# A change to a kernel

A Trainium2 kernel in raw Bass. Each change is traced through the code before it is run; then its result is given, and at the end why.

## The inputs

From the reference program:

~~~python
kernel_name = 'mk_decoder_preln_d1_seqx_r4_457c2c'
~~~

The reference program's inputs, by name, type and shape:

~~~text
x: float32 [4, 512, 512]
itok_BxS_13_99985: int32 [4, 512]
ctx_2048: float32 [4, 512, 512]
L0_attn_w_qkv: float32 [512, 6144]
L0_attn_w_gates: float32 [512, 16]
L0_attn_w_out: float32 [2048, 512]
L0_ffn_gate_w: float32 [8, 512]
L0_ffn_expert_gate: float32 [8, 352, 512]
L0_ffn_expert_up: float32 [8, 352, 512]
L0_ffn_expert_down: float32 [8, 512, 352]
L0_ffn_shared_gate: float32 [704, 512]
L0_ffn_shared_up: float32 [704, 512]
L0_ffn_shared_down: float32 [512, 704]
~~~

## The kernel

This version passes the check below. Parts that the changes do not touch are left out, as marked.

~~~python
from contextlib import ExitStack
import concourse.bass as bass
from concourse import mybir
F32 = mybir.dt.float32
F32R = mybir.dt.float32r
ALU = mybir.AluOpType
ACT = mybir.ActivationFunctionType
P = 128
BATCH, SEQ, D = 4, 512, 512
T = BATCH * SEQ
KC = D // P
TILES = T // P
# ... lines 13 to 18 left out
BLOCK = 32
POFF = {0: 0, 1: SEQ, 3: 2 * SEQ - P, 2: 2 * SEQ}
# ... lines 21 to 30 left out
EXPERTS, TOPK, INNER = 8, 2, 352
SHARED = 2 * INNER
ETILES = TOPK * T // P + EXPERTS - 1
ETABLE = ETILES + ETILES % 2
# ... lines 35 to 38 left out
CT_COLS = TOKEN_EXPERTS * KC * D
SH_COLS, SH_REST = D, SHARED - D
SH_WIDTH = 2 * D + -(-(2 * SH_REST + EXPERTS) // 64) * 64
SH_UP_COLS, SH_DOWN_COLS = KC * SH_WIDTH, SC * D
UP, DOWN = KC * 2 * INNER, IC * D
EXP_AT = CT_COLS + SH_UP_COLS + SH_DOWN_COLS
PRE_JOBS, PRE_JOB = 34, 1536
PRE_COLS = PRE_JOBS * PRE_JOB
assert PRE_COLS >= EXP_AT + EXPERTS * (UP + DOWN)
def build(nc, x, token_ids, wqk_in, wv_in, wgates, wo_in, pre, out):
    with ExitStack() as ctx:
# ... lines 50 to 52 left out
        class Region:
            def __init__(self, start):
                self.at = start
            def __call__(self, name, shape, dt=F32):
                size = 4
                for n in shape[1:]:
                    size *= n
                if dt == F32R:
                    self.at += (OPERANDS - self.at) % OPERAND_ALIGN
                t = nc.alloc_sbuf_tensor_at(name, shape, dt, offset=self.at)
                self.at += -(-size // ALIGN) * ALIGN
                return t
        def sem(name):
            return ctx.enter_context(nc.semaphore(name))
        bank = [ctx.enter_context(nc.psum_tensor(f"bank{i}", [P, 512], F32)) for i in range(8)]
        sb = Region(SBUF0)
        resid = sb("resid", [P, TILES, D])
        ident = sb("ident", [P, P])
        earlier = sb("earlier", [P, P])
        ones = sb("ones", [P, P])
        neghalf = sb("neghalf", [P, TB])
        iota = sb("iota", [P, P])
        token = sb("token", [P, TOPK, TILES])
        spare = sb("spare", [P, 1])
        stats = sb("stats", [P, TB, 6])
        meanvar = sb("meanvar", [P, TB, 2])
        vareps = sb("vareps", [P, TB])
        rstd = sb("rstd", [P, TB])
        ids = sb("ids", [P, TILES], I32)
        slot_x = sb("slot_x", [P, TILES], U32)
        expert_x = sb("expert_x", [P, XTILES], I32)
        rows_at = sb.at
        rows = sb("rows", [P, TB, D])
        xT_odd = Region(rows_at)("xT_odd", [P, 2, KC, P], F32R)
        first_region = sb.at
        store = sb("store", [P, TOKEN_EXPERTS, 2, KC, D], F32R)
        ct_hi, ct_lo = store[:, :, 0], store[:, :, 1]
        xnT = [(store[:, at, 0], store[:, at, 1]) for at in (0, 2)]
        wv = store[:, 3]
        wv_hi, wv_lo = wv[:, 0], wv[:, 1]
        sb = Region(first_region)
        x3_late = sb("x3_late", [P, PT, D])
        routing_at = sb.at
        weights_at = first_region + 4 * TILES * D
        sb = Region(weights_at)
        expert_w = sb("expert_w", [P, 2, 2 * (UP + DOWN)], F32R)
        second_region = weights_at + 4 * 2 * (UP + DOWN)
        sb = Region(second_region)
        sh_up_hi = sb("sh_up_hi", [P, KC, SH_WIDTH], F32R)
        sh_up_lo = sb("sh_up_lo", [P, KC, SH_WIDTH], F32R)
        sh_down_hi = sb("sh_down_hi", [P, SC, D], F32R)
        sh_down_lo = sb("sh_down_lo", [P, SC, D], F32R)
        raw_at = sb.at
        x3_early = sb("x3_early", [P, PT, D])
        xT_hi = sb("xT_hi", [P, KC, P], F32R)
        xT_lo = sb("xT_lo", [P, KC, P], F32R)
        act_sb = sb("act_sb", [P, SHARED])
        aT_hi = sb("aT_hi", [P, SC, P], F32R)
        aT_lo = sb("aT_lo", [P, SC, P], F32R)
        assert sb.at <= nc.sbuf_usable_end
        early_acts = Region(raw_at)("early_acts", [P, LATE_FROM - 1 - EARLY_FROM, SHARED])
        mid_acts = Region(weights_at)("mid_acts", [P, EARLY_FROM - FULL_STEPS, SHARED])
        sb = Region(second_region + 4 * 2 * (UP + DOWN))
        aT_hi_late = sb("aT_hi_late", [P, SC, P], F32R)
        aT_lo_late = sb("aT_lo_late", [P, SC, P], F32R)
        assert sb.at <= second_region + 4 * 2 * KC * SH_WIDTH
        sb = Region(first_region)
        late_acts = sb("late_acts", [P, LATE, SHARED])
        aT_hi_odd = sb("aT_hi_odd", [P, SC, P], F32R)
        aT_lo_odd = sb("aT_lo_odd", [P, SC, P], F32R)
        assert sb.at <= routing_at
        sb = Region(second_region)
# ... lines 125 to 130 stand in the diff
                self.region = sb = Region(at)
                self.chosen, self.running, self.ahead, self.places, self.above, self.restart = (
                    sb(f"{name}_{n}", [P, NE]) for n in ("chosen", "running", "ahead", "places", "above", "restart"))
                self.tile_of = sb(f"{name}_tile_of", [P, ETILES, EXPERTS - 1])
                self.tile_f = sb(f"{name}_tile_f", [P, ETILES])
                self.slot_f = sb(f"{name}_slot_f", [P, TILES])
                self.full, self.upto, self.base = (sb(f"{name}_{n}", [P, EXPERTS]) for n in ("full", "upto", "base"))
        by_router = Routing("by_router", routing_at)
        sb = by_router.region
        logits = sb("logits", [P, NE])
        choice = [sb(f"choice{c}", [P, NE]) for c in range(TOPK)]
        best = sb("best", [P, TILES, 8])
        best_at = sb("best_at", [P, TILES, 8], U32)
        best_f = sb("best_f", [P, TILES, TOPK])
        odd_f = sb("odd_f", [P, ETILES])
        share = sb("share", [P, TOPK, TILES])
        share_hi = sb("share_hi", [P, TOPK, TILES], F32R)
        share_lo = sb("share_lo", [P, TOPK, TILES])
        slot_e = sb("slot_e", [P, TOPK, TILES], U32)
        slot_bits = sb("slot_bits", [P, 2, TOPK * TILES], U32)
        slot_at = sb("slot_at", [P, 2, TOPK * TILES])
        ids_f = sb("ids_f", [P, 2, ETILES])
        weights_e = sb("weights_e", [P, ETILES])
        row_max = sb("row_max", [P, TILES])
        row_sum = sb("row_sum", [P, TILES])
        ids_e = sb("ids_e", [P, ETILES], U32)
        expert_e = sb("expert_e", [P, ETILES], I32)
        loads_e = sb("loads_e", [P, ETILES], I32)
        place_e = sb("place_e", [P, ETILES], I32)
        expert_end = sb("expert_end", [P, EXPERTS], I32)
        assert sb.at <= weights_at
        def x3(t):
            return x3_early[:, t, :] if t < PT else x3_late[:, t - PT, :]
        sb = Region(second_region)
        xn = rows
        causal = sb("causal", [P, 2, P])
        gate_den = sb("gate_den", [P, TILES, HEADS])
        denom = sb("denom", [P, TB])
        factor = sb("factor", [P, 2, TB])
        wqk = sb("wqk", [P, 2, 2, KC, DH], F32R)
        wqk_hi, wqk_lo = wqk[:, :, 0], wqk[:, :, 1]
        wo = sb("wo", [P, 2, 2, D], F32R)
        wo_hi, wo_lo = wo[:, :, 0], wo[:, :, 1]
        o_hi = sb("o_hi", [P, 2, SEQ], F32R)
        o_lo = sb("o_lo", [P, 2, SEQ], F32R)
        q = sb("q", [P, 2, SEQ], F32R)
        q_hi, q_lo = q[:, 0, :], q[:, 1, :]
        k_hi, k_lo = (sb(n, [P, SEQ], F32R) for n in ("k_hi", "k_lo"))
        by_id = Routing("by_id", sb.at)
        ids_ge = by_id.region("ids_ge", [P, TOKEN_EXPERTS + 1, TILES])
        class_len, class_end, class_base = (by_id.region(f"class_{n}", [P, CLASSES]) for n in ("len", "end", "base"))
        whole, past_first, past_second, step_first, step_second = (
            by_id.region(n, [P, TOKEN_EXPERTS]) for n in ("whole", "past_first", "past_second", "step_first", "step_second"))
        class_of = by_id.region("class_of", [P, XTILES, CLASSES - 1])
        xrows = sb("xrows", [P, TB, D])
        assert by_id.region.at <= sb.at
# ... lines 187 to 189 left out
        assert sb.at <= raw_at
        v_odd = sb("v_odd", [P, 2, TB, D], F32R)
# ... lines 192 to 195 left out
        pre_at = sb.at
        wv_raw = sb("wv_raw", [P, KC, D])
        wqk_raw = sb("wqk_raw", [P, 2, KC, DH])
        wo_raw = sb("wo_raw", [P, D])
        sb_pre = Region(pre_at)
        pre_raw = sb_pre("pre_raw", [P, PRE_JOB])
        pre_split = sb_pre("pre_split", [P, 2, PRE_JOB], F32R)
        assert sb_pre.at <= nc.sbuf_usable_end
        zeros = sb("zeros", [P, D])
        assert sb.at <= nc.sbuf_usable_end
        wqk_parts = nc.dram_tensor("wqk_parts", (HEADS, 2, P, 2 * KC * DH), F32, kind="Internal").ap()
        wo_parts = nc.dram_tensor("wo_parts", (HEADS, P, 2 * D), F32, kind="Internal").ap()
        wv_parts = nc.dram_tensor("wv_parts", (GROUPS, P, 2 * KC * D), F32, kind="Internal").ap()
        pre_parts = nc.dram_tensor("pre_parts", (P, 2, PRE_COLS), F32, kind="Internal").ap()
        xn_rows = nc.dram_tensor("xn_rows", (T, D), F32, kind="Internal").ap()
        xs = nc.dram_tensor("xs", (XTILES * P, D), F32, kind="Internal").ap()
        xs_out = nc.dram_tensor("xs_out", (XTILES * P, D), F32, kind="Internal").ap()
        x3_rows = nc.dram_tensor("x3_rows", (T + P, D), F32, kind="Internal").ap()
# ... lines 214 to 225 left out
        up_loaded down_loaded
        """ + " ".join(f"{ph}_{n}" for ph in "xse" for n in ("xT_ready", "xT_hi", "xT_lo", "up", "silu", "act", "aT_ready", "aT_hi", "aT_lo", "y", "y_out"))
        names += " " + " ".join(f"{n}{j}" for n in ("x_row", "e_row", "x_y_stored") for j in range(2))
        S = {n: sem(n) for n in names.split()}
        scat = [S[f"scat{i}"] for i in range(TB)]
        gath = [S[f"gath{i}"] for i in range(PT)]
        XT, AT, YB, X_LAST = 4, 5, 7, 6
        XT_DVE = 6
        NSUMS = SEQ // BLOCK * (P // BLOCK) * TB
        sums = bank[6][:, 0:NSUMS].rearrange("p (c a j) -> p c a j", a=P // BLOCK, j=TB)
        totals = bank[6][0:BLOCK, NSUMS:NSUMS + SEQ // BLOCK]
        FIRST_ROUTED = 12
        ZTILES = 4
        NCH = {"x": KC, "s": SC, "e": IC}
        SH_BANKS = ((0, SH_COLS), (SH_COLS, SH_COLS), (2 * SH_COLS, 2 * SH_REST + EXPERTS))
        ACT_PARTS = ((0, SH_COLS), (SH_COLS, SHARED))
        HALVES = {"x": 1, "s": 2, "e": 1}
        WIDTH = {"x": D, "s": INNER, "e": INNER}
        NSTEPS = {"x": XTILES, "s": TILES, "e": ETILES}
        def chunk(ph, c):
            total = HALVES[ph] * WIDTH[ph]
            return c * P, min(P, total - c * P)
        def by_twos(engine, step, start, stop):
            if start % 2:
                step(start // 2, 1)
                start += 1
            with engine.Fori(start // 2, stop // 2) as i:
                step(i, 0)
                step(i, 1)
            if stop % 2:
                step(stop // 2, 0)
        def by_fours(engine, step, start, stop):
            first, end = -(-start // 4), stop // 4
            for g in range(start, 4 * first):
                step(g // 4, g % 4)
            with engine.Fori(first, end) as i:
                for j in range(4):
                    step(i, j)
            for g in range(4 * end, stop):
                step(g // 4, g % 4)
        TURNED_FROM = 4
        TAIL_BANKS = ((0, 1, 2, 3), (1, 2, 3, 1))
        X_FIRST, LAST_AT = 7, 3
        HALVES_BANK = 1
        def third_bank(u):
            return 7 if u + 2 <= U - TB else 0
        FIRST_BANKS = (2, 3, 4, 6)
        FIRST_GROUPS = ((0, 2), (2, 3), (3, 4))
        FIRST_V = (0, 1, 5, 7)
        WARM = 24
        LN_LAST = 2 * BATCH + len(FIRST_GROUPS) - 1
        WG_LO = 32
        LN_X, LN_IN = 2, 5
        XN_TURN = LN_IN + 5
        def v_tile(u):
            return u + TB - 1 if 1 <= u <= U - TB else None
# ... lines 282 to 288 stand in the diff
            of = XT_DVE if ph == "e" and by_dve(g) else XT
            return bank[of][:, :].rearrange("p (k n) -> p k n", k=KC)
        LAST_PARTS = ((0, SEQ), (SEQ, SEQ), (2 * SEQ, 2 * P))
        PRE_SLOTS = [u for u in range(HEADS + 2, U) if u % TB != 1][:PRE_JOBS]
        CT_JOBS = -(-CT_COLS // PRE_JOB)
        def pre_job(u):
            return PRE_SLOTS.index(u) if u in PRE_SLOTS else None
        def xnT_slot(u):
            b, h = divmod(u, HEADS)
            t = h - XN_TURN
            return TB * (b + 1) + t if b + 1 < BATCH and 0 <= t < TB else None
        def gates_slot(u):
            b, h = divmod(u, HEADS)
            return b + 1 if b + 1 < BATCH and h == XN_TURN + TB else None
        block = ctx.enter_context(nc.Block())
        xv = x.rearrange("(t p) d -> p t d", p=P)
        ov = out[0:T].rearrange("(t p) d -> p t d", p=P)
        def triple(out_ap, a_hi, a_lo, b_hi, b_lo, first, last):
            nc.tensor.matmul(out_ap, a_hi, b_hi, start=first, stop=False)
            nc.tensor.matmul(out_ap, a_hi, b_lo, start=False, stop=False)
            return nc.tensor.matmul(out_ap, a_lo, b_hi, start=False, stop=last)
        QUADS = P // BLOCK
        def every(row, k):
            return row.rearrange("p (m k) -> p k m", k=KC)[:, k, :]
        def load_turned(tile, source, done):
            for r in range(QUADS):
                nc.sync.dma_start(tile[r * BLOCK:(r + 1) * BLOCK, :].rearrange("x (a q) -> x a q", a=QUADS),
                                  source[:, r * P:(r + 1) * P].rearrange("(a x) q -> x a q", x=BLOCK)).then_inc(done, 16)
        def plain(split):
            return split.bitcast(F32)
        def act_of(t):
            if t < FULL_STEPS or t == TILES - 1:
                return act_sb[:, :]
            if t < EARLY_FROM:
                return mid_acts[:, t - FULL_STEPS, :]
            if t < LATE_FROM - 1:
                return early_acts[:, t - EARLY_FROM, :]
            if t == LATE_FROM - 1:
                return rows[:, 2:4, :].rearrange("p a d -> p (a d)")[:, 0:SHARED]
            return late_acts[:, t - LATE_FROM, :]
        PLACES = [*range(LATE_FROM), TILES - 1, *range(LATE_FROM, TILES - 1)]
        LATE_AT = TILES - LATE
        LATE_BANKS = (3, 0, 1)
        def odd(n):
            return FULL_STEPS <= n < LATE_AT and (n - FULL_STEPS) % 2
        def aT_of(n):
            if n == LATE_AT + 1:
                return aT_hi_late, aT_lo_late
            return (aT_hi_odd, aT_lo_odd) if odd(n) or n >= LATE_AT else (aT_hi, aT_lo)
        def aT_s(n, c0, c1):
            pair = (2, 6) if n >= LATE_AT else (0, 1) if odd(n) else (AT, AT + 1)
            return bank[pair[c0 // KC]][:, c0 % KC * P:(c0 % KC + c1 - c0) * P].rearrange("p (c n) -> p c n", n=P)
        def xT_of(t):
            return (xT_odd[:, 0], xT_odd[:, 1]) if t % 2 else (xT_hi[:, :, :], xT_lo[:, :, :])
        LN_GROUPS = ((0,), (1, 2, 3)) + tuple(tuple(range(TB * b, TB * b + TB)) for b in range(1, BATCH))
        HALF = P // 2
# ... lines 345 to 356 left out
        def _(sp):
# ... lines 358 to 370 left out
            def load_ct(e):
                sp.dma_start(plain(store[:, e, :, :, :].rearrange("p l k n -> p l (k n)")), pre_parts[:, :, e * KC * D:(e + 1) * KC * D]).then_inc(S["ct_loaded"], 16)
# ... lines 373 to 396 left out
            def fill(rows_of, done, at, tiles):
                sp.dma_start(rows_of.rearrange("(t p) d -> p t d", p=P)[:, at:at + tiles, :],
                             zeros[:, :].unsqueeze(1).to_broadcast([P, tiles, D])).then_inc(S[done], 16)
# ... lines 400 to 405 left out
            fills = [(xs, "zero_filled_x", at) for at in range(0, XTILES, ZTILES)]
            sp.wait_ge(S["zeros_ready"], 1)
            for u in range(U):
# ... lines 409 to 456 left out
                if 2 <= u < 2 + len(fills):
                    rows_of, done, at = fills[u - 2]
                    fill(rows_of, done, at, min(ZTILES, rows_of.shape[0] // P - at))
                if u == 2 + len(fills):
                    for rows_of in (x3_rows, out):
# ... lines 462 to 473 left out
            def load_row(ph, source, g, j):
                load_turned(rows[:, j, :], source[bass.ds(g * P, P)], S[f"{ph}_row{j}"])
            def load_plain(ph, source, g, j):
                sp.dma_start(rows[:, j, :], source[g * P:(g + 1) * P]).then_inc(S[f"{ph}_row{j}"], 16)
            def store_y(ph, target, g, j):
                sp.wait_ge(S[f"{ph}_y_out"], g + 1)
                sp.dma_start(target[bass.ds(g * P, P)], rows[:, 2 + j, :]).then_inc(S[f"{ph}_y_stored{j}"], 16)
# ... lines 481 to 505 left out
            def store_x3(t):
                sp.wait_ge(S["x3_ready"], t + 1)
                sp.dma_start(x3_rows[t * P:(t + 1) * P], x3(t)).then_inc(S[f"x3_stored{t % 2}"], 16)
            def turn_x3(t):
                sp.wait_ge(S[f"x3_stored{t % 2}"], 16 * (t // 2) + 16)
                load_turned(x3(t), x3_rows[t * P:(t + 1) * P], S[f"x3_turned{t % 2}"])
            def load_expert(e):
                at = EXP_AT + e * (UP + DOWN)
                if e == 2:
                    sp.wait_ge(S["route_e_done"], 1)
                if e >= 2:
                    tiles_before = sp.value_load(expert_end[0:1, e - 2:e - 1], min_val=1, max_val=ETILES)
                for part, used, lo, n in (("up", "e_up", 0, UP), ("down", "e_aT_ready", UP, DOWN)):
                    if e:
                        sp.wait_ge(S[f"{part}_loaded"], 16 * e)
                    if e >= 2:
                        sp.wait_ge(S[used], tiles_before + (used == "e_aT_ready"))
                    sp.dma_start(plain(expert_w[:, e % 2, 2 * lo:2 * lo + 2 * n].rearrange("p (l n) -> p l n", l=2)),
                                 pre_parts[:, :, at + lo:at + lo + n]).then_inc(S[f"{part}_loaded"], 16)
# ... lines 525 to 553 left out
            sp.wait_ge(S["e_added"], 16 * ETILES)
# ... lines 555 to 561 left out
        def _(pool):
# ... lines 563 to 597 left out
            nc.gpsimd.iota(token[:, :, :], [[0, TOPK], [P, TILES]], base=1, channel_multiplier=1, allow_small_or_imprecise_dtypes=True).then_inc(S["zeros_ready"], 1)
# ... lines 599 to 610 left out
            def scatter_x(b, i):
                pool.wait_ge(S["xr_ready"], TB * b + i + 1)
                nc.gpsimd.indirect_dma_start(xs, bass.IndirectOffsetOnAxis(slot_x[:, TB * b + i:TB * b + i + 1], 0), xrows[:, i, :], None).then_inc(scat[i], 16)
# ... lines 614 to 628 left out
                if pre_job(u) is not None:
                    low_pre(pre_job(u))
                if b and LN_X + 3 <= h < LN_X + 5:
                    if b == 1 and h == LN_X + 3:
                        pool.wait_ge(S["zero_filled_x"], 16 * -(-XTILES // ZTILES))
                        pool.wait_ge(S["route_x_done"], 1)
                    for i in range(2 * (h - LN_X - 3), 2 * (h - LN_X - 3) + 2):
                        scatter_x(b - 1, i)
                if b and h == LN_X + 1 or b + 1 < BATCH and h == LN_IN + 1:
                    rsqrt(ln)
                    ln += 1
            last = U - 1
            pool.wait_ge(S["exp_done"], last + 1)
            nc.gpsimd.tensor_tensor(probs[:, 0:P], probs[:, 0:P], causal[:, 0, :], ALU.mult).then_inc(S["masked"], 1)
            rsqrt(ln)
            for i in range(TB):
                scatter_x(BATCH - 1, i)
            pool.wait_ge(S["y_added"], U * TB)
            for i in range(TB):
                pool.wait_ge(scat[i], 16 * BATCH)
            pieces = [(to[:, k:k + n, :], part, first + k * to.shape[2]) for to, part, first, n in (
                (sh_up_hi, 0, CT_COLS, 1), (sh_up_lo, 1, CT_COLS, 1),
                (sh_down_hi, 0, CT_COLS + SH_UP_COLS, SC // 2), (sh_down_lo, 1, CT_COLS + SH_UP_COLS, SC // 2)) for k in range(0, to.shape[1], n)]
            pool.wait_ge(S["pre_stored"], 16 * PRE_JOBS)
            for n, (to, part, first) in enumerate(pieces):
                pool.wait_ge(S["x_xT_ready"], n + 7)
                flat = plain(to.rearrange("p k n -> p (k n)"))
                half = flat.shape[1] // 2
                for at in (0, half):
                    nc.gpsimd.dma_start(flat[:, at:at + half], pre_parts[:, part, first + at:first + at + half]).then_inc(S["sh_loaded"], 16)
            def gather_x(t):
                if t >= 2:
                    pool.wait_ge(gath[(t - 2) % PT], 16 * ((t - 2) // PT) + 16)
                tiles = XEARLY if t < PT else XTILES
                nc.gpsimd.indirect_dma_start(x3(t), None, xs_out[0:tiles * P, :], bass.IndirectOffsetOnAxis(slot_x[:, t:t + 1], 0)).then_inc(gath[t % PT], 16)
            pool.wait_ge(S["sh_loaded"], 16 * SH_PIECES)
            nc.gpsimd.memset(plain(sh_down_lo[0:HALF, SC - 1, :]), 0.0).then_inc(S["sh_zeroed"], 1)
            for j in range(2):
                pool.wait_ge(S[f"x_y_stored{j}"], 16 * len(range(j, XEARLY, 2)))
            for t in range(TB):
                gather_x(t)
            rsqrt(LN_LAST)
            for t in range(TB, PT - 1):
                gather_x(t)
            rsqrt(LN_LAST + 1)
            gather_x(PT - 1)
            for j in range(2):
                pool.wait_ge(S[f"x_y_stored{j}"], 16 * len(range(j, XTILES, 2)))
            gather_x(PT)
            rsqrt(LN_LAST + 2)
            for t in range(PT + 1, TILES):
                gather_x(t)
            for k in range(3, len(LN_GROUPS)):
                rsqrt(LN_LAST + k)
            def gather(g):
                if g < 2:
# ... lines 685 to 693 stand in the diff
                    pool.wait_ge(S["e_added"], 16 * g)
                nc.gpsimd.indirect_dma_start(out, bass.IndirectOffsetOnAxis(ids_e[:, g:g + 1], 0), x3_early[:, g % E_ROWS, :], None, compute_op=ALU.add).then_inc(S["e_added"], 16)
            pool.wait_ge(S["spare_filled"], 32)
# ... lines 697 to 708 stand in the diff
            def high_v(g, k):
                if g == 0:
                    act.wait_ge(S[f"wv_first{k}"], 16)
                else:
                    act.wait_ge(S["wv_loaded"], 16 * g)
                    act.wait_ge(S["vt_ready"], TB * g)
                    act.wait_ge(S["wv_stored"], 16 * g)
                nc.scalar.activation(wv_hi[:, k, :], wv_raw[:, k, :], ACT.Copy).then_inc(S["wv_hi_done"], 1)
            def high_qk(v, c):
                act.wait_ge(S["wqk_loaded"], 16 * v + 16)
                if v:
                    act.wait_ge(S["k_ready" if c else "q_ready"], v)
                    act.wait_ge(S["wqk_stored"], 16 * v)
                nc.scalar.activation(wqk_hi[:, c, :, :], wqk_raw[:, c, :, :], ACT.Copy).then_inc(S["wqk_hi_done"], 1)
            def high_wo(w):
                act.wait_ge(S["wo_loaded"], 16 * w + 16)
                if w >= 2:
                    act.wait_ge(S["y_ready"], TB * (w - 1))
                    act.wait_ge(S["wo_stored"], 16 * w)
                nc.scalar.activation(wo_hi[:, w % 2, :], wo_raw[:, :], ACT.Copy).then_inc(S["wo_hi_done"], 1)
            def high_pre(j):
                act.wait_ge(S["pre_loaded"], 16 * j + 16)
                if j:
                    act.wait_ge(S["pre_stored"], 16 * j)
                nc.scalar.activation(pre_split[:, 0, :], pre_raw[:, :], ACT.Copy).then_inc(S["pre_hi"], 1)
            def xnT_high(t, of):
                b, i = divmod(t, TB)
                act.wait_ge(S["xnT_ready"], t + 1)
                if b >= 2:
                    act.wait_ge(S["k_ready"], HEADS * (b - 1))
                nc.scalar.activation(xnT[b % 2][0][:, :, i * P:i * P + P], bank[of][:, :].rearrange("p (k n) -> p k n", k=KC), ACT.Copy).then_inc(S["xnT_hi_done"], 1)
            def v_high(n, of):
                g, t = divmod(n, TB)
                act.wait_ge(S["vt_ready"], n + 1)
                if g >= 2:
                    act.wait_ge(S["pv_ready"], TB * (g - 1))
                nc.scalar.activation(v_of[g % 2][0][:, t, :], bank[of][:, :], ACT.Copy).then_inc(S["v_hi_done"], 1)
            def gate_copy(b):
                act.wait_ge(S["gateT_ready"], b + 1)
                if b:
                    act.wait_ge(S["gate_ready"], b)
                nc.scalar.activation(gateT[:, :], bank[3][:, :], ACT.Copy).then_inc(S["gateT_copied"], 1)
            def gate_exp(b):
                act.wait_ge(S["gate_sum"], 2 * b + 2)
                of = gate_den[:, TB * b:TB * b + TB, :]
                nc.scalar.activation(of, of, ACT.Exp, scale=-1.0).then_inc(S["gate_exp"], 1)
            def softmax_part(u):
                if u:
                    act.wait_ge(S["p_lo_done"], u)
                    act.wait_ge(S["keys_summed"], u)
                act.wait_ge(S["s_ready"], u + 1)
                for i in (0, 2, 1):
                    lo, n = LAST_PARTS[i]
                    if i == 1:
                        act.wait_ge(S["last_scores_added"], u + 1)
                    nc.scalar.activation(probs[:, lo:lo + n], bank[2 + i][:, 0:n], ACT.Tanh, scale=SCALE / SOFTCAP).then_inc(S["tanh_done"], 1)
# ... lines 765 to 834 left out
            def y_copy(ph, i, j, wait=True, of=YB):
# ... lines 836 to 838 left out
                nc.scalar.activation(rows[:, 2 + j, :], bank[of][:, :], ACT.Copy).then_inc(S[f"{ph}_y_out"], 1)
            def y_copy_e(g):
                act.wait_ge(S["e_y"], g + 1)
                if g >= E_ROWS:
                    act.wait_ge(S["e_added"], 16 * (g - E_ROWS + 1))
                nc.scalar.activation(x3_early[:, g % E_ROWS, :], bank[YB][:, :], ACT.Copy).then_inc(S["e_y_out"], 1)
# ... lines 845 to 855 left out
            def step(ph, i, j, first=False, last=False, wait=True):
                g = 2 * i + j
                W = WIDTH[ph]
# ... lines 859 to 870 left out
            def step_e(g):
# ... lines 872 to 875 left out
                if g < ETILES - 1:
# ... lines 877 to 929 left out
            def exp_logits(n, t0, t1):
                act.wait_ge(S["minus_max"], n)
                part = logits[:, t0 * EXPERTS:t1 * EXPERTS]
                nc.scalar.activation(part, part, ACT.Exp).then_inc(S["exp_router"], 1)
# ... lines 934 to 948 left out
            for g in range(ETILES):
                step_e(g)
            aT_high_s(LATE_AT + 1)
            y_copy_e(ETILES - 1)
            aT_high_s(LATE_AT + 2)
        @block.vector
        def _(dve):
# ... lines 956 to 972 left out
            def turn(tile, to=bank[XT]):
                return nc.vector.transpose(to[:, :], tile.rearrange("p (a y k) -> p k a y", a=QUADS, y=BLOCK))
# ... lines 975 to 1124 left out
            def sum_keys(u):
                for j in range(TB):
                    cols = probs[:, POFF[j]:POFF[j] + SEQ - P * j].rearrange("p (c k) -> p c k", k=BLOCK)
                    last = nc.vector.tensor_reduce(sums[:, j * P // BLOCK:, 0, j], cols, mybir.AxisListType.X, ALU.add, apply_transpose=True)
                last.then_inc(S["keys_summed"], 1)
            def add_last_scores(u):
                dve.wait_ge(S["s_ready"], u + 1)
                at = POFF[TB - 1] % SEQ
                halves = bank[HALVES_BANK][:, 0:2 * P].rearrange("p (a n) -> p n a", a=2)
                nc.vector.tensor_reduce(bank[2 + POFF[TB - 1] // SEQ][:, at:at + P], halves, mybir.AxisListType.X, ALU.add).then_inc(S["last_scores_added"], 1)
            def y_factors(u, between=None):
                b, h = divmod(u, HEADS)
                dve.wait_ge(S["keys_summed"], u + 1)
                for a in range(1, P // BLOCK):
                    last = nc.vector.tensor_copy(sums[0:BLOCK, :, a, :], sums[a * BLOCK:a * BLOCK + BLOCK, :, 0, :])
# ... lines 1140 to 1142 left out
                link(nc.vector.tensor_reduce(totals, sums[0:BLOCK, :, :, :].rearrange("p c a j -> p c (a j)"), mybir.AxisListType.X, ALU.add))
                for a in range(P // BLOCK):
                    rows_of = slice(a * BLOCK, a * BLOCK + BLOCK)
                    last = nc.vector.tensor_tensor(denom[rows_of, :], totals.rearrange("p (t a) -> p t a", a=P // BLOCK)[:, :, a], gate_den[rows_of, TB * b:TB * b + TB, h], ALU.mult)
# ... lines 1147 to 1232 left out
                    o_low(u - 1)
                if u >= 2 and v_tile(u) is not None:
                    y_add(u - 2, 3)
                if 0 < u < U - 1:
                    y_factors(u - 1, lambda: add_last_scores(u))
                elif u == 0:
                    add_last_scores(0)
                if u >= 2 and v_tile(u) is None:
                    y_add(u - 2, 3)
                route_x(u)
                if b and LN_X + 2 <= h < LN_X + 4:
                    for i in range(2 * (h - LN_X - 2), 2 * (h - LN_X - 2) + 2):
                        if b > 1:
                            dve.wait_ge(scat[i], 16 * (b - 1))
                        ln_apply(ln - 1, TB * (b - 1) + i, xrows[:, i, :], "xr_ready")
                if b + 1 < BATCH and LN_IN + 2 <= h < LN_IN + 4:
                    for i in range(2 * (h - LN_IN - 2), 2 * (h - LN_IN - 2) + 2):
                        dve.wait_ge(S["xnT_ready"], TB * b + i + 1)
                        ln_apply(ln - 1, TB * (b + 1) + i, xn[:, i, :], "xn_ready")
                if gates_slot(u):
                    gate_plus(gates_slot(u))
            p_last()
            def ln_stats_x(first, end):
                dve.wait_ge(S["y_added"], TB * U)
                for i in range(first, end):
                    ln_stats(ln, TB * (BATCH - 1) + i)
            def ln_apply_x():
                for i in range(TB):
                    dve.wait_ge(scat[i], 16 * (BATCH - 1))
                    ln_apply(ln, TB * (BATCH - 1) + i, xrows[:, i, :], "xr_ready")
            def weights_ready(part, g):
                loads = dve.value_load(loads_e[0:1, g:g + 1], min_val=16, max_val=16 * EXPERTS)
                dve.wait_ge(S[part], loads)
            def xT_low(ph, g):
                if ph == "e":
                    weights_ready("up_loaded", g)
                dve.wait_ge(S[f"{ph}_xT_hi"], g + 1)
                nc.vector.tensor_tensor(xT_lo[:, :, :], xT_bank(ph, g), xT_hi[:, :, :].bitcast(F32), ALU.subtract).then_inc(S[f"{ph}_xT_lo"], 1)
            def turn_rows_x(i, j):
                dve.wait_ge(S["x_xT_lo"], 2 * i + j)
                dve.wait_ge(S[f"x_row{j}"], 16 * QUADS * i + (16 if j else 32 - 16 * QUADS))
                turn(rows[:, j, :]).then_inc(S["x_xT_ready"], 1)
            def turn_x3(t):
                dve.wait_ge(S["s_xT_lo"], t)
                dve.wait_ge(S[f"x3_turned{t % 2}"], 16 * QUADS * (t // 2 - TURNED_FROM // 2) + 16 * QUADS)
                turn(x3(t)).then_inc(S["s_xT_ready"], 1)
            def shared_add(n):
                if n >= LATE_AT:
                    dve.wait_ge(S[f"late_loaded{n - LATE_AT}"], 16)
                dve.wait_ge(S["s_y"], n + 1)
                row = resid[:, PLACES[n], :]
                nc.vector.tensor_tensor(row, bank[y_bank(n)][:, :], row, ALU.add).then_inc(S["s_y_out"], 1)
            def turn_row_parts_e(t, lo, hi):
                if lo == 0:
                    dve.wait_ge(S[f"e_row{t % 2}"], 16 * (t // 2) + 16)
                    dve.wait_ge(S["e_xT_lo"], t - 1)
# ... lines 1289 to 1295 stand in the diff
            def step(ph, g, j=0, first=False, last=False, between=None):
                W, H = WIDTH[ph], HALVES[ph]
                for i in range(H):
                    dve.wait_ge(S[f"{ph}_silu"], H * g + i + 1)
                    part = act_sb[:, i * W:i * W + W]
                    if ph == "e":
                        nc.vector.scalar_tensor_tensor(out=part, in0=bank[1][:, 0:W], scalar=weights_e[:, g:g + 1], in1=part, op0=ALU.mult, op1=ALU.mult).then_inc(S["e_act"], 1)
                    else:
                        nc.vector.tensor_tensor(part, part, bank[X_FIRST if first else 0][:, 0:W], ALU.mult).then_inc(S["x_act"], 1)
                if not last:
                    xT_low(ph, g + 1)
                if ph == "e" and first:
                    shared_add(LATE_AT - 1)
                if between:
                    between()
                if ph == "e":
                    weights_ready("down_loaded", g)
                last_x = last and ph == "x"
                parts = LAST_PARTS_X if last_x else aT_parts(ph)
                for n, (c0, c1) in enumerate(parts):
                    w = chunk(ph, c0)[1]
                    of = last_bank(c0, c1) if last_x else aT_bank(ph, c0, c1, w)
                    read = n + 1 if last_x else sum(p[0] // KC <= c0 // KC for p in parts)
                    dve.wait_ge(S[f"{ph}_aT_hi"], len(aT_parts(ph)) * g + read)
                    nc.vector.tensor_tensor(aT_lo[0:w, c0:c1, :], of, aT_hi[0:w, c0:c1, :].bitcast(F32), ALU.subtract).then_inc(S[f"{ph}_aT_lo"], 1)
            def add_x(t):
                dve.wait_ge(gath[t % PT], 16 * (t // PT) + 16)
                row = resid[:, t, :]
                nc.vector.tensor_tensor(row, row, x3(t), ALU.add).then_inc(S["x_added"], 1)
            def stats_3(t):
                dve.wait_ge(S["x_added"], t + 1)
                ln_stats(0, t)
                for k, group in enumerate(LN_GROUPS):
                    if t == group[-1]:
                        ln_eps(LN_LAST + k, [i % TB for i in group])
            def apply_3(k):
                for t in LN_GROUPS[k]:
                    ln_apply(LN_LAST + k, t, x3(t), "x3_ready")
            def xT_low_s(t):
                dve.wait_ge(S["s_xT_hi"], t + 1)
                hi, lo = xT_of(t)
                nc.vector.tensor_tensor(lo, bank[XT][:, :].rearrange("p (k n) -> p k n", k=KC), hi.bitcast(F32), ALU.subtract).then_inc(S["s_xT_lo"], 1)
            xT_low("x", 0)
            y_factors(U - 2)
            o_low(U - 1)
            for i in range(TB):
                y_add(U - 2, i, TAIL_BANKS[0][i])
            def last_y():
                for i in range(1, TB):
                    y_add(U - 1, i, TAIL_BANKS[1][i])
            step("x", 0, first=True, between=lambda: sum_keys(U - 1))
            y_factors(U - 1)
            y_add(U - 1, 0, TAIL_BANKS[1][0])
            step("x", 1, between=last_y)
            turn_rows_x(1, 1)
            ln_stats_x(0, TB // 2)
# ... lines 1352 to 1370 left out
            def mult_s(g, i):
# ... lines 1372 to 1375 left out
                part = act_of(g)[:, lo:hi]
                nc.vector.tensor_tensor(part, part, bank[2][:, SH_REST:2 * SH_REST] if i else bank[1][:, 0:SH_COLS], ALU.mult).then_inc(S["s_act"], 1)
# ... lines 1378 to 1397 left out
            def below_max(t0, t1):
                dve.wait_ge(S["logits_read"], t1)
                part = by_tile(logits, t0, t1)
                link(nc.vector.tensor_reduce(row_max[:, t0:t1], part, mybir.AxisListType.X, ALU.max))
                nc.vector.tensor_tensor(part, part, over(row_max[:, t0:t1], t1 - t0), ALU.subtract).then_inc(S["minus_max"], 1)
            def find_best(n, t0, t1):
                dve.wait_ge(S["exp_router"], n)
                part = by_tile(logits, t0, t1)
                link(nc.vector.tensor_reduce(row_sum[:, t0:t1], part, mybir.AxisListType.X, ALU.add))
                link(nc.vector.reciprocal(row_sum[:, t0:t1], row_sum[:, t0:t1]))
                link(nc.vector.tensor_tensor(part, part, over(row_sum[:, t0:t1], t1 - t0), ALU.mult))
                for t in range(t0, t1):
                    top = nc.vector.max(best[:, t, :], part[:, t - t0, :])
                link(top)
                for t in range(t0, t1):
                    top = nc.vector.max_index(best_at[:, t, :], best[:, t, :], part[:, t - t0, :])
                link(top)
            def choose(t0, t1):
                of = slice(t0, t1)
                link(nc.vector.tensor_copy(best_f[:, of, :], best_at[:, of, 0:TOPK]))
# ... lines 1418 to 1420 left out
                for c in range(TOPK):
# ... lines 1422 to 1434 left out
            def hot_tiles():
                n = TOPK * TILES
                link(nc.vector.tensor_tensor(tile_hot[:, :, :], iota[:, 0:ETABLE].unsqueeze(1).to_broadcast([P, n, ETABLE]),
                                             slot_at[:, 1, :].unsqueeze(2).to_broadcast([P, n, ETABLE]), ALU.is_equal))
            def hot_values(i, values):
                n = TOPK * TILES
                return nc.vector.tensor_tensor(tile_vals[:, :, i * ETABLE:(i + 1) * ETABLE], tile_hot[:, :, :],
                                               values[:, :, :].rearrange("p c t -> p (c t)").unsqueeze(2).to_broadcast([P, n, ETABLE]), ALU.mult)
            def read_table():
                dve.wait_ge(S["table_ready"], 1)
                table = bank[2]
                link(nc.vector.tensor_scalar(ids_f[:, 0, :], table[:, 0:ETILES], 0.5, spare[:, 0:1], ALU.is_lt, ALU.mult))
                link(nc.vector.scalar_tensor_tensor(out=ids_f[:, 1, :], in0=table[:, 0:ETILES], scalar=-1.0, in1=ids_f[:, 0, :], op0=ALU.add, op1=ALU.add))
                nc.vector.tensor_copy(ids_e[:, :], ids_f[:, 1, :]).then_inc(S["ids_ready"], 1)
                link(nc.vector.tensor_copy(weights_e[:, :], table[:, ETABLE:ETABLE + ETILES]))
                link(nc.vector.tensor_tensor(weights_e[:, :], table[:, 2 * ETABLE:2 * ETABLE + ETILES], weights_e[:, :], ALU.add))
            def tables():
                w = by_router
                route_tiles(w, ETILES, expert_e)
# ... lines 1454 to 1498 left out
            for c in range(TOPK):
# ... lines 1500 to 1523 left out
            for g in range(ETILES - 1):
                ahead = g + 2 < ETILES and by_dve(g + 2)
# ... lines 1526 to 1528 left out
                if g + 3 < ETILES and by_dve(g + 3):
                    turn_row_parts_e(g + 3, 0, 8)
            step("e", ETILES - 1, last=True, between=lambda: aT_low_s(LATE_AT))
# ... lines 1532 to 1536 left out
        def _(pe):
# ... lines 1538 to 1604 left out
            def weights_ready(part, v, c=0):
                if part == "wqk":
# ... lines 1607 to 1610 left out
                elif part == "wv":
# ... lines 1612 to 1718 left out
            def transpose_rows_x(g):
                pe.wait_ge(S[f"x_row{g % 2}"], 16 * (g // 2) + 16)
                for k in range(KC):
                    last = nc.tensor.transpose(bank[XT][:, k * P:k * P + P], every(rows[:, g % 2, :], k), ident[:, :])
# ... lines 1723 to 1746 left out
            def act_of_chunk(ph, c):
                c0, w = chunk(ph, c)
                return every(act_sb[:, 0:D], c) if ph == "x" else act_sb[:, c0:c0 + w]
# ... lines 1750 to 1766 left out
            def matrix(g):
                e = pe.value_load(expert_x[0:1, bass.ds(g, 1)], min_val=0, max_val=TOKEN_EXPERTS - 1)
                return [lambda k, w=P, m=m: m[0:w, bass.ds(e, 1), k, :].rearrange("p a n -> p (a n)") for m in (ct_hi, ct_lo)]
# ... lines 1770 to 1798 left out
            def up_s(g, between=None):
                pe.wait_ge(S["s_xT_lo"], g + 1)
                hi, lo = xT_of(g)
                for j in range(3):
                    if g and j != 1:
                        pe.wait_ge(S["s_act"], 2 * g - 1 + j // 2)
                    at, n = SH_BANKS[j]
                    of = slice(at, at + n)
# ... lines 1807 to 1838 left out
            def slot_table():
                pe.wait_ge(S["chosen_ready"], 3)
                n = TOPK * TILES
# ... lines 1842 to 1844 left out
            def place(g):
                return pe.value_load(place_e[0:1, bass.ds(g, 1)], min_val=0, max_val=1)
            def e_up(g, p, first=False, between=None):
                products = [[lambda k, at=part + c * INNER: expert_w[:, bass.ds(p, 1), at + 2 * INNER * k:at + 2 * INNER * k + INNER].rearrange("p a n -> p (a n)")
                             for part in (0, UP)] for c in range(2)]
                up("e", g, products, first, between)
            def e_down(g, p, second, between=None):
                down("e", g, *[lambda c, w, at=part: expert_w[0:w, bass.ds(p, 1), at + c * D:at + c * D + D].rearrange("p a n -> p (a n)")
                               for part in (2 * UP, 2 * UP + DOWN)], second, between)
            def transpose_rows_e(i, j):
                pe.wait_ge(S[f"e_row{j % 2}"], 32 * i + 16 * (j // 2) + 16)
                for k in range(KC):
                    last = nc.tensor.transpose(bank[XT][:, k * P:k * P + P], rows[:, j % 4, k * P:k * P + P], ident[:, :])
                last.then_inc(S["e_xT_ready"], 1)
            def e_step(i, j, first=False, second=True, early=False):
# ... lines 1860 to 1863 left out
                else:
                    p = place(g - 1)
                    if early or not by_dve(E_ROWS + j + 1):
# ... lines 1867 to 1898 left out
            by_fours(pe, e_step, 2, ETILES - 2)
            last = ETILES - 1
# ... lines 1901 to 1904 left out
            at = place(last - 1)
            e_up(last, place(last))
            transpose_act_s(LATE_AT)
            e_down(last - 1, at, True)
            at = place(last)
            transpose_act("e", last)
            def turn_next_and_down():
                transpose_act_s(LATE_AT + 1)
                e_down(last, at, True)
# ... lines 1914 to 1916 left out
def kernel(x, itok_BxS_13_99985, ctx_2048, L0_attn_w_qkv, L0_attn_w_gates, L0_attn_w_out, L0_ffn_gate_w, L0_ffn_expert_gate, L0_ffn_expert_up, L0_ffn_expert_down, L0_ffn_shared_gate, L0_ffn_shared_up, L0_ffn_shared_down):
# ... lines 1918 to 1922 left out
    wg = np.zeros((D, P), np.float32)
# ... lines 1924 to 1926 left out
    down = np.zeros((EXPERTS, IC * P, D), np.float32)
    down[:, :INNER] = f(L0_ffn_expert_down).transpose(0, 2, 1)
    halves = [m[of] for of in (slice(0, SH_COLS), slice(SH_COLS, SHARED)) for m in (f(L0_ffn_shared_gate), f(L0_ffn_shared_up))] + [f(L0_ffn_gate_w)]
    sh_up = np.zeros((D, SH_WIDTH), np.float32)
    sh_up[:, :2 * SHARED + EXPERTS] = np.concatenate(halves, 0).T
    sh_down = np.zeros((SC * P, D), np.float32)
# ... lines 1933 to 1935 left out
    arrays = {
        "x": c(f(x).reshape(T, D)),
# ... lines 1938 to 1941 left out
        "wo_in": c(f(L0_attn_w_out).reshape(HEADS, DH, D)),
# ... lines 1943 to 1947 left out
    args.append(nc.dram_tensor("out", (T + P, D), F32, kind="ExternalOutput").ap())
    build(nc, *args)
    r = run_bass_kernel_spmd(nc, [arrays], core_ids=[0])
    return r.results[0]["out"][:T].reshape(BATCH, SEQ, D)
~~~

## The check

Each version is built for the chip and then run in the instruction-level simulator with its race detector on. The run must end, and the outputs must be finite and agree with the reference within bounds. A version can fail by a data race, a semaphore race, a deadlock, NaN or inf, wrong values, a read of memory that it has not written, or a refusal by the build. The simulator fills memory that was never written with NaN and refuses most reads of bytes that still belong to an earlier tile.

## Change 1, to the kernel above

~~~diff
--- before.py
+++ after.py
@@ -125,6 +125,9 @@
         place_hot = sb("place_hot", [P, TOPK * TILES, P], F32R)
         tile_hot = sb("tile_hot", [P, TOPK * TILES, ETABLE])
         tile_vals = sb("tile_vals", [P, TOPK * TILES, 3 * ETABLE], F32R)
+        DEEP = (0, 2)
+        more_rows = Region(second_region)("more_rows", [P, len(DEEP), D])
+        assert len(DEEP) * D <= TOPK * TILES * P
         NE = EXPERTS * TILES
         class Routing:
             def __init__(self, name, at):
@@ -282,7 +285,14 @@
         def v_before(u):
             return min(TB + max(u - 1, 0), U)
         SH_PIECES = 2 * (2 * KC + 4)
-        E_ROWS, E_AHEAD = 4, 6
+        E_ROWS = 4
+        def row_depth(g):
+            return 2 * E_ROWS if g % E_ROWS in DEEP else E_ROWS
+        def gathered_after(g):
+            return g - (8 if g % E_ROWS in DEEP else 6)
+        def rows_e(g):
+            at = g % E_ROWS
+            return rows[:, at, :] if g % row_depth(g) < E_ROWS else more_rows[:, DEEP.index(at), :]
         def by_dve(g):
             return g >= E_ROWS and g % 2 == 0
         def xT_bank(ph, g):
@@ -685,9 +695,9 @@
                     pool.wait_ge(S["s_xT_ready"], TILES - 1 + g)
                 else:
                     pool.wait_ge(S[f"e_row{g % 2}"], 16 * (g // 2))
-                if g >= E_ROWS:
-                    pool.wait_ge(S["e_xT_ready"], g - E_ROWS + 1)
-                nc.gpsimd.indirect_dma_start(rows[:, g % E_ROWS, :], None, x3_rows, bass.IndirectOffsetOnAxis(ids_e[:, g:g + 1], 0)).then_inc(S[f"e_row{g % 2}"], 16)
+                if g >= row_depth(g):
+                    pool.wait_ge(S["e_xT_ready"], g - row_depth(g) + 1)
+                nc.gpsimd.indirect_dma_start(rows_e(g), None, x3_rows, bass.IndirectOffsetOnAxis(ids_e[:, g:g + 1], 0)).then_inc(S[f"e_row{g % 2}"], 16)
             def add_rows(g):
                 pool.wait_ge(S["e_y_out"], g + 1)
                 if g:
@@ -697,12 +707,14 @@
             for j in range(2):
                 pool.wait_ge(S[f"x3_stored{j}"], 16 * (TILES // 2))
             pool.wait_ge(S["ids_ready"], 1)
-            for g in range(E_AHEAD):
-                gather(g)
+            for g in range(ETILES):
+                if gathered_after(g) < 0:
+                    gather(g)
             pool.wait_ge(S["stored"], 16 * (LATE_AT + 1))
             for g in range(ETILES):
-                if g + E_AHEAD < ETILES:
-                    gather(g + E_AHEAD)
+                for t in range(g, ETILES):
+                    if gathered_after(t) == g:
+                        gather(t)
                 add_rows(g)
         @block.scalar
         def _(act):
@@ -1289,7 +1301,7 @@
                 to = xT_bank("e", t)
                 for n in range(lo, hi):
                     i, q = n // QUADS, n % QUADS
-                    part = rows[i * BLOCK:(i + 1) * BLOCK, t % E_ROWS, :].rearrange("p (k n) -> p k n", k=KC)[:, :, q * BLOCK:(q + 1) * BLOCK]
+                    part = rows_e(t)[i * BLOCK:(i + 1) * BLOCK, :].rearrange("p (k n) -> p k n", k=KC)[:, :, q * BLOCK:(q + 1) * BLOCK]
                     last = nc.vector.transpose(to[q * BLOCK:(q + 1) * BLOCK, :, i * BLOCK:(i + 1) * BLOCK], part)
                 if hi == QUADS * QUADS:
                     last.then_inc(S["e_xT_ready"], 1)
~~~

### Trace

1. The diff, hunk by hunk.
 - Layout: adds `DEEP = (0, 2)`, and `more_rows` [P, 2, 512] F32 at `second_region`, with an assert against `place_hot`'s size.
 - Helpers: `E_ROWS` stays 4. `E_AHEAD` = 6 goes. `row_depth`, `gathered_after` and `rows_e` come in.
 - Pool `gather`: the target becomes `rows_e(g)`, and the `e_xT_ready` wait uses `row_depth(g)`.
 - Pool loops: the prelude and the steady gathers are driven by `gathered_after`.
 - Vector `turn_row_parts_e`: reads `rows_e(t)`.

2. Sizes. T = 2048, TILES = 16 and TOPK = 2, so ETILES = 32 + 7 = 39. The assert compares 2*512 = 1024 with 32*128 = 4096 and holds. `more_rows` takes 4096 bytes per partition, inside `place_hot`'s 16384. No total grows, since the region is laid over existing bytes.

3. Which buffer does each tile use? For even g, `row_depth` is 8. Tiles 0 and 2 have g % 8 < 4 and use `rows` slots 0 and 2. Tile 4 goes to `more_rows[0]`, tile 6 to `more_rows[1]`, tile 8 to `rows` slot 0, tile 10 to slot 2, and tile 12 to `more_rows[0]`. Odd tiles have depth 4 and always use `rows` 1 or 3. Tile 38 gives 38 % 8 = 6, so `more_rows[1]`.

4. Does the tensor engine read the wrong buffer, given that `transpose_rows_e` still reads `rows[:, j % 4, ...]`? `by_dve(g)` is true for even g from 4 on, so the tensor engine has tiles 0 to 3 and the odd ones, all in `rows`. Every tile in `more_rows` is an even one from 4 on, and `turn_row_parts_e` reads it through `rows_e(t)`. Reader and writer agree.

5. The order of gathers. `gathered_after` is g-8 for even and g-6 for odd tiles. It is negative for 0, 1, 2, 3, 4, 5, 6, so seven gathers are in the prelude. In the main loop, g=0 issues 8, g=1 issues 7, g=2 issues 10, g=3 issues 9. The last ones are 38 at g=30 and 37 at g=31. Each tile is gathered once. The wait `S[f"e_row{g % 2}"], 16 * (g // 2)` needs order only within a parity, and each parity ascends. For tile 6 it asks 48, from tiles 0, 2 and 4.

6. Buffer reuse inside the ring. Tile 8 overwrites `rows` slot 0 and waits `e_xT_ready` >= 1, that is tile 0 transposed. Tile 12 overwrites `more_rows[0]` and waits for 5, so tile 4 is transposed. Tile 38 waits for 31, so tile 30 is done. Tile 7 waits for 4, so tile 3 is done. The ring closes against its own readers. Could a gather block `add_rows`? Tile 8 before `add_rows(0)` needs tile 0's transpose and, by its `e_row0` wait, the gathers of tiles 0, 2, 4 and 6, none of which depends on `add_rows(0)`. Tile 38 before `add_rows(30)` needs tile 30's transpose, which precedes its output. No cycle shows.

7. Who else owns the bytes at `second_region`? First `place_hot`. The slot table's matmuls read it. `read_table` waits `table_ready` and then increments `ids_ready`, and Pool waits `ids_ready` >= 1 before the first gather. The name `table_ready` says the table matmuls are complete; the body of `slot_table` is partly left out. On that reading `place_hot` is finished when tile 4 is gathered.

8. Next owner: `expert_w` is [P, 2, 2*(UP+DOWN)] at `weights_at`. UP = 4*2*352 = 2816. DOWN = IC*D, with IC = 3 for 352 inner columns, gives 1536. One slot is 2*4352*4 = 34816 bytes. `second_region = weights_at + 4 * 2 * (UP + DOWN)` is therefore `weights_at` + 34816, exactly where slot 1 of `expert_w` starts, apart from an alignment pad at the front of `expert_w`. The values of `OPERANDS` and `OPERAND_ALIGN` are left out. `aT_hi_late` is placed another 34816 bytes on, at `second_region + 4 * 2 * (UP + DOWN)`, which agrees with slot 1 lying there.

9. So `more_rows` covers floats 0 to 1023 of `expert_w[:, 1, :]`. These are the "up" high parts: chunk k starts at 2*INNER*k = 704k, so all of chunk 0 and 320 columns of chunk 1. The assert in the diff compares only with `place_hot` and says nothing about this owner.

10. When does slot 1 live? `load_expert(1)` writes `expert_w[:, 1, 0:2*UP]` from `pre_parts`, waiting on `up_loaded` >= 16 and nothing on the gathers. `load_expert(3)`, `(5)` and `(7)` write the same bytes. They wait `up_loaded` and `S["e_up"]` for the tiles of earlier experts. No wait in `load_expert` names `e_row0`, `e_row1` or `e_xT_ready`. The calling lines of the sync engine (525 to 553) are left out, but they are untouched by the diff, so no wait on the new gathers was added there.

11. From the other side: gather of tile 4 waits `x3_stored`, `ids_ready` and `e_row0` >= 32. None of these orders it with the completion of `up_loaded` for expert 1. Two DMAs, one on the sync queue and one on the Pool queue, write the same SBUF bytes. The Trainium skill's page "DMA: Bandwidth & Descriptors" says that nothing orders DMAs across the engines except a wait on the completion semaphore. Neither side waits on the other.

12. Could some unseen order between those first two writes rescue it? Take later trips. Tile 12's gather is issued at main-loop g=4 after `e_xT_ready` >= 5. The tensor engine's `e_up` with p = 1 reads `expert_w[:, bass.ds(p, 1), ...]` for every tile of experts 1, 3, 5 and 7. With 39 slots over 8 experts, an expert takes about 4 or 5 tiles, so slot 1 is in use roughly for tiles 4 to 9, 13 to 18 and so on. Writes into `more_rows` come for tiles 4, 6, 12, 14, 20, 22, 28, 30, 36 and 38. `gather` waits on neither `e_up` nor `up_loaded`, so these writes meet live weights, their loads and the matmul reads. In the other direction, a weight load can land on gathered rows before the vector engine's transpose reads them.

13. Even with a lucky order the contents would be wrong: either expert 1's up weights are replaced by token rows, or tile 4's rows by weights. Both are finite, so wrong values may lie behind the race. Nothing here gives NaN, as the bytes were written before, but the simulator may refuse a read of bytes that still belong to the other tensor.

14. Legality. The indirect DMA writes a plain F32 SBUF row of 512 elements, as before. The vector transposes read the same block shape from `more_rows`, at start partitions multiple of 32. Nothing here suggests a refusal by the build.

15. Weighing: ring depths, semaphore counts and readers are consistent. The fault is the placement: `more_rows` lies over slot 1 of `expert_w`, with gathers unordered against the loads from the sync queue and against the tensor engine's reads. The race detector should meet this before any output is compared, with wrong values as the second possibility. The forecast is a data race.

Verdict before the run: it fails with a data race (chance of passing: 4 in 100).

### Result

The version failed with a data race.

~~~text
RaceCondition: Single-core race (core 0)
WRITE(more_rows_89) without proper synchronization with prior op WRITE(expert_w_68) that updates up_loaded to 32, but this WRITE only waited on up_loaded >= 0. Both are SDMA packets (numbered per (queue, engine) ring, over the whole run, in the order their producers registered them): prior is packets on HWDGE queue of SP (qSPDynamicHW) engines 0,1,2,3,4,5,6,7,8,9,10,11,12,13,14,15 (#543 on engine 0); current is packets on SWDGE queue 0 (qPoolDynamic) engines 0,1,2,3,4,5,6,7,8,9,10,11,12,13,14,15 (#60 on engine 0): different DMA queues, and nothing but a waited semaphore orders packets across q [cut]
Prior Instruction I-1139 :  SP DMACopy wait:S[up_loaded]>=16 out=[dt.float32@expert_w_68_set+8704:[[17408, 128], [2816, 2], [1, 2816]]] in=[dt.float32@pre_parts_set+21504:[[52224, 256], [1, 1], [1, 2816]]] queue=qSPDynamicHW mode=Copy oob_is_err=True cce_op=AluOpType.bypass single_packet=False ant_dge_precooked=False  update:S[up_loaded]+=16
Current Instruction I-1960 :  PL DMACopy out=[dt.float32@more_rows_89_set:[[1024, 128], [1, 512]]] in=[dt.float32@x3_rows_set:[[512, 2176], [1, 512]], dt.uint32@ids_e_119_set+4:[[39, 128], [1, 1]], R[Pool_last_index_1958]] queue=qPoolDynamic mode=Copy oob_is_err=True cce_op=AluOpType.bypass single_packet=False ant_dge_precooked=False  update:S[e_row0]+=16
~~~

## Trying a fix

Step 11 found it: `expert_w` slot 1 (+8704 floats) loaded by I-1139, raising `up_loaded` to 32, meets the `more_rows` gather I-1960, which waited on `up_loaded` >= 0. The repair needs disjoint bytes: dead `sh_up_lo` space after `aT_lo_late` avoids recurring waits on weight traffic. The message is cut.

~~~diff
--- before.py
+++ after.py
@@ -116,4 +116,6 @@
         aT_hi_late = sb("aT_hi_late", [P, SC, P], F32R)
         aT_lo_late = sb("aT_lo_late", [P, SC, P], F32R)
+        DEEP = (0, 2)
+        more_rows = sb("more_rows", [P, len(DEEP), D])
         assert sb.at <= second_region + 4 * 2 * KC * SH_WIDTH
         sb = Region(first_region)
@@ -126,7 +128,4 @@
         tile_hot = sb("tile_hot", [P, TOPK * TILES, ETABLE])
         tile_vals = sb("tile_vals", [P, TOPK * TILES, 3 * ETABLE], F32R)
-        DEEP = (0, 2)
-        more_rows = Region(second_region)("more_rows", [P, len(DEEP), D])
-        assert len(DEEP) * D <= TOPK * TILES * P
         NE = EXPERTS * TILES
         class Routing:
~~~

Without pads, slot 1 ends at 34816 bytes past `second_region`, the late operands at 40960 and `more_rows` at 45056, within the existing limit of 47104. Shared weights there are likely dead once all logits have led to `table_ready` and `ids_ready`. The routing tables end lower, near 36864. The risks are hidden alignment pads, which the assert would catch, and a left-out order between the two transposing engines; both look small. Chance of passing: 86 in 100.

The patched version passed the check.

The run confirms that the build accepts this placement and that the check finds no race; the patched version was not run on a chip. The patch cures the overlap and keeps both deeper rings, adding no waits. The forecast guesses at left-out lines: the byte ends take SC as 6, and the shared weights being dead rests on partly printed `up_s` and `slot_table`. The move was tested as a whole, and no other printed place needs mending.

## Why change 1 failed

The rule that decides the case is stated by the message and by the Trainium skill's page "DMA: Bandwidth & Descriptors": only a waited completion semaphore orders a DMA on the Pool queue after an earlier one on the sync queue. In the passing kernel every `gather(g)` of the expert phase wrote to `rows`, which lies apart from `expert_w`. A chip could be harmed too: token rows and weights share bytes, and no wait orders their writes.

The trace in hindsight. The forecast was right, and steps 8 to 11 decided it.

Step 13 is false in "either expert 1's up weights are replaced by token rows, or tile 4's rows by weights": for that pair a third order exists, gather, transpose, then load, which spoils neither. The reported failure is the race, so the result does not show whether values would have been wrong.

Step 12's "roughly for tiles 4 to 9, 13 to 18" is a guess about the routing. Step 6 reads a count of `e_xT_ready` as naming one tile, but both the tensor engine and the vector engine raise it, and the lines that would fix their order are partly left out. Step 7 rested on the left-out body of `slot_table`, step 10 partly on the left-out calls of `load_expert`. The result settles the doubt whether an unseen wait ordered the pair. The second hazard, `e_up` reading slot 1 under later gathers, is absent from the patched version, since the bytes no longer overlap.

To carry over. When a new buffer is laid over a reused SBUF region, compute its byte range against every tensor placed there, including a second slot of one that starts lower, and find the wait or explicit drain that orders its accesses with those of each owner whose bytes it shares; an assert against one owner proves nothing about the others.
